# A change to a kernel

A Trainium2 kernel in raw Bass. Each change is traced through the code before it is run; then its result is given, and at the end why.

## The inputs

From the reference program:

~~~python
kernel_name = 'mk_xattn_seq_d1_seqx_r4_954da3'
~~~

The reference program's inputs, by name, type and shape:

~~~text
x: float32 [16, 112, 1024]
ctx_4096: float32 [16, 375, 1024]
L0_xattn_Wq: float32 [1024, 1024]
L0_xattn_Aq: float32 [1024, 16]
L0_xattn_Bq: float32 [16, 1024]
L0_xattn_Wk: float32 [1024, 256]
L0_xattn_Ak: float32 [1024, 16]
L0_xattn_Bk: float32 [16, 256]
L0_xattn_Wv: float32 [1024, 256]
L0_xattn_Av: float32 [1024, 16]
L0_xattn_Bv: float32 [16, 256]
L0_xattn_Wo: float32 [1024, 1024]
L0_xattn_Ao: float32 [1024, 16]
L0_xattn_Bo: float32 [16, 1024]
~~~

## The kernel

This version passes the check below. Parts that the changes do not touch are left out, as marked.

~~~python
from contextlib import ExitStack
import concourse.bass as bass
from concourse import mybir
ALU = mybir.AluOpType
ACT = mybir.ActivationFunctionType
AX = mybir.AxisListType
F32 = mybir.dt.float32
F32R = mybir.dt.float32r
B, NQ, H = 16, 112, 1024
NT = 375
NH, NKV, HD = 32, 8, 32
R = 16
LORA = 32.0 / 16.0
P = 128
KC = H // P
HALVES = 2
JH = NKV // HALVES
RH = NH // NKV
QH = RH * NQ
KVW = NKV * HD
TC = 3
TR = NT // TC
NTE = NT + 1
QG = 4
GROUPS = B // QG
SM = 1.0 / float(HD) ** 0.5
ROWS = B * NQ
OT = ROWS // P
BANK = 512
WBLK = H
assert TR * TC == NT and QH <= BANK and OT * P == ROWS and GROUPS * QG == B
STK = 3 * HD
NS = TC * JH
NN = JH * RH
STM = STK + 1
NAT = 0
STB = 2
TURN = 3
# ... lines 39 to 52 stand in the diff
COST = {"S": QH, "P": 4 * QH, "D": 4 * QH, "N": NTE, "M": 2 * NQ, "V": 3 * KVW, "T": 2 * NT, "K": 3 * NTE,
        "W": 2 * BANK, "O": 6 * BANK}
LAG = 2
OLAG = 4
def half_order(h, has):
    dense = []
    if h == 0:
        for k in range(KC):
            dense += [("V", t, k) for t in range(TC) if "V" in has]
            dense += [("T", k - LAG, 0)] if "T" in has and k >= LAG else []
    if h == 1:
        for k in range(KC):
            dense += [("K", 0, k)] if "K" in has else []
            dense += [("T", KC - LAG + k // 2, 0)] if "T" in has and k % 2 == 0 and k // 2 < LAG else []
        dense += [("K", 1, k) for k in range(KC) if "K" in has]
    for name, first in (("W0", 0), ("W1", 4), ("W2", 8)):
        if name in has:
# ... lines 70 to 76 stand in the diff
    for piece in dense:
        while plan and plan[0][2] * total <= at:
            order.append((plan[0][0], plan[0][1], 0))
            at += COST.get(plan.pop(0)[0], 0)
        order.append(piece)
        at += COST[piece[0]]
    order += [(kind, i, 0) for kind, i, _ in plan]
    assert "K" not in has or order.index(("K", 0, KC - 1)) < order.index(("E0", 0, 0))
    return order + [("E", 0, 0)]
def score_bank(i):
    return DEN if i in S_IN_DEN else STB
def at_least(eng, sem, n):
    if not isinstance(n, int) or n > 0:
        eng.wait_ge(sem, n)
def xattn_kernel(nc, x, ctxt, Wq, Aq, Bq, Wk, Ak, Bk, Wv, Av, Bv, Wo, Ao, Bo, out):
    stack = ExitStack()
    with stack:
# ... lines 94 to 101 left out
        def place(name, shape, dt, at):
            n = 4
            for s in shape[1:]:
                n *= s
            return nc.alloc_sbuf_tensor_at(name, shape, dt, offset=at), at + (n + 31) // 32 * 32
        r_small = region(512 + 128 + 128 + 2 * NQ * 4 + 512)
# ... lines 108 to 110 left out
        r_ct = region(2 * KC * QG * NQ * 4)
        r_cin = region(TC * H * 4)
        r_ks = region(2 * NKV * NTE * 4)
        r_v = region(2 * TC * KVW * 4)
        r_x = region(QG * H * 4 + 2 * QG * QH * 4)
        at = r_small
        ident, at = place("ident", [P, P], F32, at)
        ones, at = place("ones", [TR, HD], F32, at)
        maxima, at = place("maxima", [NQ, HALVES, JH * RH], F32, at)
        neg_max, at = place("neg_max", [JH * RH, HALVES, NQ], F32R, at)
        a_in, at = place("a_in", [P, KC, R], F32, at)
        a_dup, at = place("a_dup", [P, KC, 4, 32], F32, r_ab)
        b_in, at = place("b_in", [P, H], F32, at)
        wq_hi, at = place("wq_hi", [P, KC, H], F32R, r_w)
        wq_lo, at = place("wq_lo", [P, KC, H], F32R, at)
        at = r_w
        qst = [None, None]
        for par in range(2):
# ... lines 129 to 135 stand in the diff
        assert at <= r_kv
        wk_hi, at = place("wk_hi", [P, KC, KVW], F32R, r_kv)
        wk_lo, at = place("wk_lo", [P, KC, KVW], F32R, at)
        wv_hi, at = place("wv_hi", [P, KC, KVW], F32R, at)
        wv_lo, at = place("wv_lo", [P, KC, KVW], F32R, at)
        xt_hi, at = place("xt_hi", [P, KC, QG * NQ], F32R, r_ct)
        xt_lo, at = place("xt_lo", [P, KC, QG * NQ], F32R, at)
        ct_hi, at = place("ct_hi", [P, KC, NTE], F32R, r_ct)
        ct_lo, at = place("ct_lo", [P, KC, NTE], F32R, r_ct + KC * QG * NQ * 4)
        ctx_in, at = place("ctx_in", [TR, TC, H], F32, r_cin)
        wo_hi, at = place("wo_hi", [P, KC, H], F32R, r_kv)
        wo_lo, at = place("wo_lo", [P, KC, H], F32R, r_ct)
        assert at <= r_ks
        kst, v_sb = [None, None], [None, None]
        at = r_ks
        for par in range(2):
            kst[par], at = place(f"k_stack{par}", [P, NKV, NTE], F32R, at)
        at = r_v
        for par in range(2):
            v_sb[par], at = place(f"v{par}", [TR, TC, KVW], F32, at)
        x_in, at = place("x_in", [NQ, QG, H], F32, r_x)
        qev_hi, at = place("q_out_hi", [P, QG, RH, NQ], F32R, at)
        qev_lo, at = place("q_out_lo", [P, QG, RH, NQ], F32R, at)
        def staging(tag, at):
            raw = [None, None]
            wsum = [None, None]
            for par in range(2):
                raw[par], at = place(f"w_raw{tag}{par}", [P, WBLK], F32, at)
                wsum[par], at = place(f"w_sum{tag}{par}", [P, WBLK], F32, at)
            a_st, at = place(f"a_stack{tag}", [P, KC, P], F32R, at)
            b_st, at = place(f"b_stack{tag}", [P, H], F32R, at)
            return raw, wsum, a_st, b_st, at
        raw1, wsum1, ast1, bst1, at = staging("_qkv", r_ks)
# ... lines 169 to 184 stand in the diff
        ident_set = sem("ident_set")
        ones_row = sem("ones_row")
        ab_in = sem("ab_in")
        raw_in = [sem("raw_in0"), sem("raw_in1")]
        a_placed_pad = sem("a_pads")
        a_placed = sem("a_placed")
        a_turned = sem("a_turned")
# ... lines 192 to 216 left out
        q_in = [[sem(f"q_in{h}{par}") for par in range(2)] for h in range(HALVES)]
        nat_done = sem("nat_done")
        max_done = sem("max_done")
        m_turned = sem("m_turned")
        m_neg = sem("m_neg")
        m_in = [sem("m_in0"), sem("m_in1")]
        st_done = sem("st_done")
        exp_done = sem("exp_done")
# ... lines 225 to 235 stand in the diff
        o_added = sem("o_added")
        out_stored = [sem("out_stored0"), sem("out_stored1")]
        block = stack.enter_context(nc.Block())
        x_rows = x.rearrange("b q n -> (b q) n")
        out_rows = out.rearrange("b q n -> (b q) n")
        def ct_bank(b, k):
            return NAT + k % 2 if isinstance(b, int) and b == 0 else TURN
        def q_bank(g, c):
            first = isinstance(g, int) and g == 0 and c in (2, 3)
            return CTX + c % 2 if first else DENSE + c % 2
        def natural(w):
            return w.rearrange("(k p) n -> k p n", p=P)
        W_ALL = [
# ... lines 249 to 253 left out
        AB_LOADS = [16 * 5, 16 * 10, 16 * 15, 16 * (15 + NKV + 4)]
        RAW_LOADS = []
        for g in range(FIRST_BLOCK[4]):
            before = RAW_LOADS[g - 2] if g >= 2 else 0
            RAW_LOADS.append(before + 16 * (JH if g >= QKV_BLOCKS else 1))
# ... lines 259 to 262 left out
        def wait_lo(eng, g):
            eng.wait_ge(w_lo[lo_by_pool(g)], lo_count(g))
        def wait_qkv(eng):
            wait_lo(eng, QKV_BLOCKS - 1)
            wait_lo(eng, KC - 1)
        def w_block(w, n):
            if w == 0:
                return wq_hi[:, n, :], wq_lo[:, n, :]
            if w == W_O:
                return wo_hi[:, n, :], wo_lo[:, n, :]
# ... lines 273 to 289 stand in the diff
                W, A, Bm, width = W_ALL[w]
                if w:
                    sp.wait_ge(a_placed, w)
                    sp.wait_ge(b_lo, w)
                if w == W_O:
                    heads = A.rearrange("(g r d) e -> g d r e", g=NKV, r=RH)
                    for g in range(NKV):
                        half, j = g // JH, g % JH
                        sp.dma_start(a_in[j * HD:(j + 1) * HD, half * RH:(half + 1) * RH, :], heads[g]
                                     ).then_inc(ab_in, 16)
                else:
                    sp.dma_start(a_in[:, :, :], A.rearrange("(k p) r -> p k r", p=P)).then_inc(ab_in, 16)
                for quad in range(4):
                    sp.dma_start(b_in[32 * quad:32 * quad + R, 0:width], Bm).then_inc(ab_in, 16)
            def load_raw(w, n):
                W = W_ALL[w][0]
                g = FIRST_BLOCK[w] + n
                raw = raw2 if w == W_O else raw1
                if g >= 2:
                    sp.wait_ge(w_summed, g - 1)
                if w == W_O:
                    half, r = n // RH, n % RH
                    for j in range(JH):
                        row = ((half * JH + j) * RH + r) * HD
                        sp.dma_start(raw[g % 2][j * HD:(j + 1) * HD, :], W[row:row + HD, :]).then_inc(raw_in[g % 2], 16)
                elif w == 0:
                    sp.dma_start(raw[g % 2][:, :], W[n * P:(n + 1) * P, :]).then_inc(raw_in[g % 2], 16)
                else:
                    sp.dma_start(raw[g % 2][:, :].rearrange("p (k n) -> p k n", k=4),
                                 W[n * 4 * P:(n + 1) * 4 * P, :].rearrange("(k p) n -> p k n", p=P)
                                 ).then_inc(raw_in[g % 2], 16)
            def load_x(g):
                sp.dma_start(x_in[:, :, :], x[bass.ds(g * QG, QG), :, :].rearrange("b q n -> q b n")
                             ).then_inc(x_loaded, 16)
            def load_ctx(b):
                sp.dma_start(ctx_in[:, :, :],
                             ctxt[bass.ds(b, 1), :, :].rearrange("b (t p) n -> p (b t) n", p=TR)
                             ).then_inc(ctx_loaded, 16)
            sp.wait_ge(zeroed, 1)
# ... lines 329 to 337 left out
            def store_q(g, half):
                sp.wait_ge(q_lo_set, g * 2 * RH + (half + 1) * RH)
                for hl, t in ((0, qev_hi), (1, qev_lo)):
                    sp.dma_start(q_scr[hl, bass.ds(g * QG, QG), half, :, :].rearrange("b p n -> p b n"),
                                 t[:, :, :, :].bitcast(F32).rearrange("p b r q -> p b (r q)")
                                 ).then_inc(q_stored, 16)
            def next_x(g):
                sp.wait_ge(xt_turned, (g + 1) * KC)
# ... lines 346 to 354 left out
            with sp.Fori(1, GROUPS - 1) as g:
# ... lines 356 to 360 left out
            def load_q(pair, off, h):
                b = 2 * pair + off
                for n, hl in enumerate((0, 1, 0)):
                    sp.dma_start(qst[off % 2][32 * n:32 * n + HD, h * JH:(h + 1) * JH, :].bitcast(F32),
                                 q_scr[hl, bass.ds(b, 1), h, :, :].rearrange("b (j d) n -> d (b j) n", d=HD)
                                 ).then_inc(q_in[h][off % 2], 16)
            sp.wait_ge(q_stored, GROUPS * HALVES * 32)
            sp.wait_ge(q_done, GROUPS * 2 * RH)
            for off in range(2):
                for h in range(HALVES):
                    load_q(0, off, h)
            def store_attn(b, h):
# ... lines 373 to 390 stand in the diff
                sp.dma_start(out_rows[bass.ds(t * P, P), :], res[par][:, :]).then_inc(out_stored[par], 16)
            def step(pair, off, has):
# ... lines 393 to 405 stand in the diff
                        elif kind == "M":
                            sp.wait_ge(m_neg, 2 * (b + 1) + h + 1)
                            sp.dma_start(qst[(off + 1) % 2][STK:STM, h * JH:(h + 1) * JH, :].bitcast(F32)
                                         .rearrange("p j (r q) -> p (j r) q", r=RH),
                                         neg_max[:, h, :].bitcast(F32)).then_inc(m_in[h], 16)
                        elif kind == "W" and i + 1 in range(2, KC):
                            load_raw(W_O, i + 1)
                        elif kind == "E" and "Q" in has[h]:
                            sp.wait_ge(st_done, NS * (2 * b + h + 1))
                            load_q(pair, off + 2, h)
            def wo_factors():
# ... lines 417 to 430 stand in the diff
                sp.wait_ge(out_stored[par], 16 * (OT // 2))
        @block.gpsimd
        def _(pool):
            def pool_lo(w, n):
                g = FIRST_BLOCK[w] + n
                pool.wait_ge(w_hi, g + 1)
                hi, lo = w_block(w, n)
# ... lines 438 to 455 left out
            def step(pair, off, has):
                b = 2 * pair + off
                for h in range(HALVES):
                    n = 2 * b + h
                    for kind, i, k in half_order(h, has[h]):
                        if kind == "S" and i == 2 * JH - 1:
                            at_least(pool, den_done, n)
                            pool.wait_ge(exp_done, NS * n + 2 * JH)
                            pool.tensor_tensor(prob_sum[:, :, :], probs[:, 0, :, :], probs[:, 1, :, :], ALU.add
                                               ).then_inc(psum_added, 1)
                        elif kind == "S" and i == NS - 1:
                            pool.wait_ge(psum_added, 2 * n + 1)
                            pool.wait_ge(exp_done, NS * (n + 1))
                            pool.tensor_tensor(prob_sum[:, :, :], prob_sum[:, :, :], probs[:, 2, :, :], ALU.add
                                               ).then_inc(psum_added, 1)
                        elif kind == "W" and lo_by_pool(QKV_BLOCKS + i):
                            pool_lo(W_O, i)
            run_steps(pool, step, lambda: None)
        @block.tensor
        def _(pe):
# ... lines 476 to 480 left out
            def turn_a(w, bank):
# ... lines 482 to 484 left out
                for k in range(KC):
                    mm = pe.transpose(ps[:, bank + k // 4, (k % 4) * P:(k % 4 + 1) * P],
                                      a_dup[:, k, :, :].rearrange("p a r -> p (a r)"), ident[:, :])
                mm.then_inc(a_turned, 1)
            def fold(w, n, bank):
# ... lines 490 to 497 left out
                for m in range(2):
                    if width == H:
                        mm = pe.matmul(ps[:, bank + m, :], a_st[:, n, :], b_st[:, m * BANK:(m + 1) * BANK],
                                       start=True, stop=True)
                    else:
                        for k in range(2):
                            mm = pe.matmul(ps[:, bank + m, k * KVW:(k + 1) * KVW], a_st[:, 4 * n + 2 * m + k, :],
                                           b_st[:, 0:KVW], start=True, stop=True)
                mm.then_inc(folded, 1)
            def turn_x(g, k):
                if k == 0:
                    pe.wait_ge(x_loaded, 16 * g + 16)
                at_least(pe, xt_lo_set, g * KC + k - 1)
                for b in range(QG):
                    mm = pe.transpose(ps[:, NAT + k % 2, b * NQ:(b + 1) * NQ], x_in[:, b, k * P:(k + 1) * P],
                                      ident[0:NQ, 0:NQ])
                mm.then_inc(xt_turned, 1)
            def q_piece(g, c, k):
                cols = slice(c * P, (c + 1) * P)
                return mm3(ps[:, q_bank(g, c), 0:QG * NQ], wq_hi[:, k, cols], wq_lo[:, k, cols],
                           xt_hi[:, k, :], xt_lo[:, k, :], k == 0, k == KC - 1)
            def q_chunk(g, c):
                if c >= 1:
                    pe.wait_ge(q_lo_set, g * 2 * RH + c - 1)
                for k in range(KC):
# ... lines 523 to 525 left out
                    if c == 2 * RH - 1:
                        if k == KC - 1:
                            mm.then_inc(q_done, 1)
                        if isinstance(g, int) and g == GROUPS - 1:
# ... lines 530 to 534 left out
            def turn_ctx(b, k):
# ... lines 536 to 538 left out
                if bank != TURN:
                    at_least(pe, ct_lo_set, k - 1)
                elif k == 0:
                    pe.wait_ge(k_lo_set, NKV * b)
                else:
                    pe.wait_ge(ct_lo_set, b * KC + k)
                for t in range(TC):
                    mm = pe.transpose(ps[:, bank, t * TR:(t + 1) * TR], ctx_in[:, t, k * P:(k + 1) * P],
# ... lines 547 to 573 left out
            with pe.Fori(1, GROUPS - 1) as g:
# ... lines 575 to 582 left out
            def step(pair, off, has):
                b = 2 * pair + off
                cur, nxt = off % 2, (off + 1) % 2
                for h in range(HALVES):
                    n = 2 * b + h
                    m = 2 * (b + 1) + h
                    for kind, i, k in half_order(h, has[h]):
                        if kind == "V":
                            if k == 0 and i == 0:
                                at_least(pe, k_lo_set, NKV * (b + 1) + JH)
                            dst = ps[0:TR, VA + i // 2, (i % 2) * KVW:(i % 2 + 1) * KVW]
                            rows = slice(i * TR, (i + 1) * TR)
# ... lines 595 to 602 left out
                        elif kind == "T":
                            turn_ctx(b + 2, i)
                        elif kind == "K":
                            if k == 0:
                                at_least(pe, v_set, 2 * (b + 1) + 2)
# ... lines 608 to 611 left out
                            cols = slice(i * P, (i + 1) * P)
                            mm = mm3(ps[:, (VA, TURN)[i], 0:NTE], wk_hi[:, k, cols], wk_lo[:, k, cols],
                                     ct_hi[:, k, :], ct_lo[:, k, :], k == 0, k == KC - 1)
                            if k == KC - 1:
                                mm.then_inc(k_done, 1)
                        elif kind == "S":
                            if i == 0:
                                pe.wait_ge(m_in[h], 16 * (b + 1))
                            same = [s for s in range(i) if score_bank(s) == score_bank(i)]
# ... lines 621 to 627 stand in the diff
                                pe.wait_ge(a_lo, W_O + 1)
                            g, c = h * JH + i % JH, i // JH
                            pe.matmul(ps[0:TR, score_bank(i), 0:QH], kst[cur][0:STM, g, c * TR:(c + 1) * TR],
                                      qst[cur][0:STM, g, :], start=True, stop=True).then_inc(st_done, 1)
                        elif kind == "N":
                            if i == 0:
                                pe.wait_ge(q_in[h][nxt], 48 * (pair + (off + 1) // 2 + 1))
                                pe.wait_ge(k_lo_set, JH * (m + 1))
                                at_least(pe, m_neg, m)
                            at_least(pe, max_done, NN * m + i - 1)
                            g, rr = h * JH + i // RH, i % RH
                            mm = pe.matmul(ps[0:NQ, NAT + i % 2, 0:NTE], qst[nxt][0:STK, g, rr * NQ:(rr + 1) * NQ],
                                           kst[nxt][0:STK, g, :], start=True, stop=True)
                            mm.then_inc(nat_done, 1)
                        elif kind == "M":
                            pe.wait_ge(max_done, NN * (m + 1))
                            pe.transpose(ps[0:JH * RH, NAT, 0:NQ], maxima[:, h, :], ident[0:NQ, 0:NQ]
                                         ).then_inc(m_turned, 1)
                        elif kind == "P":
                            pe.wait_ge(exp_done, NS * n + JH * (i + 1))
                            if i == 0:
                                at_least(pe, attn_set, n)
                                pe.wait_ge(v_set, 2 * (b + 1))
                            for j in range(JH):
                                g = h * JH + j
                                mm = pe.matmul(ps[HD * j:HD * (j + 1), CTX, 0:QH],
                                               v_sb[cur][:, i, g * HD:(g + 1) * HD], probs[:, i, j, :],
                                               start=(i == 0), stop=(i == TC - 1))
                            mm.then_inc(pv_done, 1)
                        elif kind == "D":
                            denominators(n - 1)
                        elif kind == "W":
                            if i == 0:
                                pe.wait_ge(v_set, 2 * B)
                            fold(W_O, i, FOLD_O)
                        elif kind == "O":
                            if i == 0:
                                pe.wait_ge(at_lo_set, 1)
                                pe.wait_ge(m_neg, 2 * B)
# ... lines 667 to 669 left out
            def o_piece(par, m, k, bank):
                cols = slice(m * BANK, (m + 1) * BANK)
                return mm3(ps[:, bank + m, :], at_hi[par][:, k, :], at_lo[par][:, k, :],
                           wo_hi[:, k, cols], wo_lo[:, k, cols], k == 0, k == KC - 1)
            def denominators(n):
                pe.wait_ge(psum_added, 2 * n + 2)
                for j in range(JH):
                    mm = pe.matmul(ps[HD * j:HD * (j + 1), DEN, 0:QH], ones[:, :], prob_sum[:, j, :],
                                   start=True, stop=True)
                mm.then_inc(den_done, 1)
            def wo_factors():
                turn_a(W_O, CTX)
            run_steps(pe, step, wo_factors)
            denominators(2 * B - 1)
            def tile(pair, par):
                t = 2 * pair + par
                pe.wait_ge(at_lo_set, t + 1)
                for m in range(2):
                    at_least(pe, o_added, 2 * t + m - 1)
# ... lines 689 to 693 left out
            with pe.Fori(1, OT // 2) as pair:
# ... lines 695 to 697 left out
        def _(act):
            def ab_hi(w, bank):
# ... lines 700 to 702 left out
                at_least(act, folded, FIRST_BLOCK[w])
                act.activation(b_st[:, 0:width], b_in[:, 0:width], ACT.Copy).then_inc(b_hi, 1)
                act.wait_ge(a_turned, w + 1)
                act.activation(a_st[:, :, :].rearrange("p k n -> p (k n)"),
                               ps[:, bank:bank + 2, :].rearrange("p a n -> p (a n)"), ACT.Copy, scale=LORA
                               ).then_inc(a_hi, 1)
            def block_hi(w, n):
# ... lines 710 to 712 left out
                act.activation(hi, (wsum2 if w == W_O else wsum1)[g % 2][:, :], ACT.Copy).then_inc(w_hi, 1)
            def x_hi(g, k):
                act.wait_ge(xt_turned, g * KC + k + 1)
                act.activation(xt_hi[:, k, :], ps[:, NAT + k % 2, 0:QG * NQ], ACT.Copy).then_inc(xt_hi_set, 1)
            def q_hi(g, c):
                if c % RH == 0:
                    at_least(act, q_stored, 32 * (2 * g + c // RH))
                act.wait_ge(q_done, g * 2 * RH + c + 1)
                act.activation(qev_hi[:, :, c % RH, :],
                               ps[:, q_bank(g, c), 0:QG * NQ].rearrange("p (b q) -> p b q", b=QG), ACT.Copy
                               ).then_inc(q_hi_set, 1)
            def ctx_hi(b, k):
                act.wait_ge(ct_turned, b * KC + k + 1)
                act.activation(ct_hi[:, k, 0:NT], ps[:, ct_bank(b, k), 0:NT], ACT.Copy).then_inc(ct_hi_set, 1)
            def k_hi(b, par, half, j):
                act.wait_ge(k_done, 2 * b + half + 1)
                at_least(act, st_done, NS * (2 * (b - 2) + half + 1))
                for quad in range(2):
                    op = act.activation(kst[par][HD * quad:HD * (quad + 1), half * JH + j, :],
                                        ps[HD * j:HD * (j + 1), (VA, TURN)[half], 0:NTE], ACT.Copy)
# ... lines 733 to 751 left out
            with act.Fori(1, GROUPS - 1) as g:
# ... lines 753 to 762 left out
            def step(pair, off, has):
                b = 2 * pair + off
                cur, nxt = off % 2, (off + 1) % 2
                for h in range(HALVES):
                    n = 2 * b + h
                    m = 2 * (b + 1) + h
                    for kind, i, k in half_order(h, has[h]):
                        if kind == "V" and k == KC - 1 and i >= 1:
                            act.wait_ge(v_done, 2 * (b + 1) + i)
                            wide = 2 * KVW if i == 1 else KVW
                            c0 = 0 if i == 1 else 2
                            act.activation(v_sb[nxt][:, c0:i + 1, :].rearrange("p c n -> p (c n)"),
                                           ps[0:TR, VA + i // 2, 0:wide], ACT.Copy).then_inc(v_set, 1)
                        elif kind == "T":
                            ctx_hi(b + 2, i)
                        elif kind == "E0":
                            k_hi(b + 2, cur, 0, i)
                        elif kind == "E1":
                            k_hi(b + 1, nxt, 1, i)
                        elif kind == "S":
                            c, j = i // JH, i % JH
                            act.wait_ge(st_done, NS * n + i + 1)
                            at_least(act, pv_done, 3 * n + c - 2)
# ... lines 786 to 791 stand in the diff
                            act.activation(neg_max[:, h, :], ps[0:JH * RH, NAT, 0:NQ], ACT.Copy, scale=-1.0
                                           ).then_inc(m_neg, 1)
                        elif kind == "W":
# ... lines 795 to 810 stand in the diff
        @block.vector
        def _(dve):
            dve.memset(a_dup[:, :, :, :].rearrange("p k a r -> p (k a r)"), 0.0).then_inc(a_placed_pad, 1)
            dve.wait_ge(a_placed_pad, 1)
            def ab_place(w):
                dve.wait_ge(ab_in, AB_LOADS[w])
                at_least(dve, a_turned, w)
                for quad in range(4):
                    op = dve.tensor_copy(a_dup[:, :, quad, 0:R], a_in[:, :, :])
                op.then_inc(a_placed, 1)
            def ab_lo(w, bank):
# ... lines 822 to 827 left out
                for quad in (1, 3):
                    rows = slice(32 * quad, 32 * quad + 32)
                    st = a_st[rows, :, :].rearrange("p k n -> p (k n)")
                    op = dve.scalar_tensor_tensor(out=st, in0=ps[rows, bank:bank + 2, :].rearrange("p a n -> p (a n)"),
                                                  scalar=LORA, in1=st, op0=ALU.mult, op1=ALU.subtract)
                op.then_inc(a_lo, 1)
            def block_sum(w, n, bank):
# ... lines 835 to 840 left out
                if w == 0:
                    for m in range(2):
                        cols = slice(m * BANK, (m + 1) * BANK)
                        op = dve.tensor_tensor(
                            wsum[g % 2][:, cols].rearrange("p (r j d) -> p j r d", r=RH, j=JH),
                            ps[:, bank + m, :].rearrange("p (j r d) -> p j r d", j=JH, r=RH),
                            raw[g % 2][:, cols].rearrange("p (j r d) -> p j r d", j=JH, r=RH), ALU.add)
                else:
                    op = dve.tensor_tensor(wsum[g % 2][:, :], ps[:, bank:bank + 2, :].rearrange("p a n -> p (a n)"),
# ... lines 850 to 859 left out
            def x_lo(g, k):
                dve.wait_ge(xt_hi_set, g * KC + k + 1)
                dve.tensor_tensor(xt_lo[:, k, :], ps[:, NAT + k % 2, 0:QG * NQ], xt_hi[:, k, :], ALU.subtract
                                  ).then_inc(xt_lo_set, 1)
            def q_lo(g, c):
                dve.wait_ge(q_hi_set, g * 2 * RH + c + 1)
                dve.tensor_tensor(qev_lo[:, :, c % RH, :],
                                  ps[:, q_bank(g, c), 0:QG * NQ].rearrange("p (b q) -> p b q", b=QG),
                                  qev_hi[:, :, c % RH, :], ALU.subtract).then_inc(q_lo_set, 1)
            def ctx_lo(b, k):
                dve.wait_ge(ct_hi_set, b * KC + k + 1)
                dve.tensor_tensor(ct_lo[:, k, 0:NT], ps[:, ct_bank(b, k), 0:NT], ct_hi[:, k, 0:NT], ALU.subtract
                                  ).then_inc(ct_lo_set, 1)
            def k_lo(b, par, half, j):
                dve.wait_ge(k_hi_set, NKV * b + half * JH + j + 1)
                dve.tensor_tensor(kst[par][2 * HD:3 * HD, half * JH + j, :],
                                  ps[HD * j:HD * (j + 1), (VA, TURN)[half], 0:NTE],
                                  kst[par][0:HD, half * JH + j, :], ALU.subtract).then_inc(k_lo_set, 1)
# ... lines 878 to 904 left out
            with dve.Fori(1, GROUPS - 1) as g:
                for c in range(2 * RH - 1):
                    q_lo(g, c)
                for k in range(KC):
                    x_lo(g + 1, k)
                q_lo(g, 2 * RH - 1)
            for c in range(2 * RH - 1):
                q_lo(GROUPS - 1, c)
            for k in range(KC):
# ... lines 914 to 930 stand in the diff
                for h in range(HALVES):
                    n = 2 * b + h
                    m = 2 * (b + 1) + h
                    for kind, i, k in half_order(h, has[h]):
                        if kind == "T":
                            ctx_lo(b + 2, i)
                        elif kind == "E0":
                            k_lo(b + 2, cur, 0, i)
                        elif kind == "E1":
                            k_lo(b + 1, (off + 1) % 2, 1, i)
                        elif kind == "N":
# ... lines 942 to 959 stand in the diff
                                  ).then_inc(at_lo_set, 1)
            def add_residual(pair, par):
                t = 2 * pair + par
                dve.wait_ge(res_in[par], 16 * (pair + 1))
                for m in range(2):
                    dve.wait_ge(o_done, 2 * t + m + 1)
                    part = res[par][:, m * BANK:(m + 1) * BANK]
                    bank = NAT if isinstance(pair, int) and t == 0 else DENSE
                    dve.tensor_tensor(part, ps[:, bank + m, :], part, ALU.add).then_inc(o_added, 1)
# ... lines 969 to 984 stand in the diff
                add_residual(OT // 2 - 1, par)
_INS = ['x', 'ctx_4096', 'L0_xattn_Wq', 'L0_xattn_Aq', 'L0_xattn_Bq', 'L0_xattn_Wk', 'L0_xattn_Ak', 'L0_xattn_Bk',
        'L0_xattn_Wv', 'L0_xattn_Av', 'L0_xattn_Bv', 'L0_xattn_Wo', 'L0_xattn_Ao', 'L0_xattn_Bo']
_OUTS = [((B, NQ, H), 'float32')]
def kernel(**inputs):
    import numpy as _np
    import concourse.bacc as _bacc
# ... lines 992 to 995 left out
    for name in _INS:
        a = _np.ascontiguousarray(inputs[name])
        arrays[f"in_{name}_dram"] = a
        args.append(nc.dram_tensor(f"in_{name}_dram", a.shape, _mybir.dt.from_np(a.dtype), kind="ExternalInput").ap())
    for i, (shape, dtype) in enumerate(_OUTS):
        dt = _mybir.dt.from_np(_np.dtype(dtype))
        args.append(nc.dram_tensor(f"out_{i}_dram", shape, dt, kind="ExternalOutput").ap())
# ... lines 1003 to 1005 left out
~~~

## The check

Each version is built for the chip and then run in the instruction-level simulator with its race detector on. The run must end, and the outputs must be finite and agree with the reference within bounds. A version can fail by a data race, a semaphore race, a deadlock, NaN or inf, wrong values, a read of memory that it has not written, or a refusal by the build. The simulator fills memory that was never written with NaN and refuses most reads of bytes that still belong to an earlier tile.

## Change 1, to the kernel above

~~~diff
--- before.py
+++ after.py
@@ -39,14 +39,14 @@
 VA, VB = 4, 5
 CTX = 6
 DEN = 7
-S_IN_DEN = (5, 7, 9, 11)
+S_IN_DEN = (3, 5, 7, 9, 11)
 FOLD = 2
 FOLD_O = 4
 DENSE = 4
 PLAN = sorted(
     [("S", i, 0.01 + 0.07 * i) for i in range(TC * JH)]
-    + [("P", 0, 0.38), ("P", 1, 0.60), ("P", 2, 0.94), ("D", 0, 0.05)]
-    + [("R", 0, 0.09), ("R", 1, 0.15), ("R", 2, 0.21), ("R", 3, 0.27), ("A", 0, 0.34)]
+    + [("P", 0, 0.31), ("P", 1, 0.59), ("P", 2, 0.94), ("A", 0, 0.04), ("D", 0, 0.05)]
+    + [("G1", 0, 0.20), ("G2", 0, 0.45), ("G3", 0, 0.50)]
     + [("N", i, 0.03 + 0.052 * i) for i in range(JH * RH)] + [("M", 0, 0.90)]
     + [("E0", j, 0.62 + 0.08 * j) for j in range(JH)] + [("E1", j, 0.03 + 0.06 * j) for j in range(JH)],
     key=lambda item: item[2])
@@ -70,7 +70,7 @@
             for n in range(first, first + 4):
                 dense += [("W", n, 0)] if n < KC else []
                 dense += [("O", n - OLAG, 0)] if OLAG <= n < KC + OLAG else []
-    need = {"S": "A", "P": "A", "D": "D", "R": "D", "A": "D", "N": "N", "M": "N", "E0": "K", "E1": "E1"}
+    need = {"S": "A", "P": "A", "D": "D", "A": "D", "G1": "G", "G2": "G", "G3": "G", "N": "N", "M": "N", "E0": "K", "E1": "E1"}
     plan = [item for item in PLAN if need[item[0]] in has]
     order, at = [], 0
     total = sum(COST.get(piece[0], 0) for piece in dense + plan)
@@ -129,7 +129,9 @@
             qst[par], at = place(f"q_stack{par}", [P, NKV, QH], F32R, at)
         probs, at = place("probs", [TR, TC, JH, QH], F32, at)
         prob_sum, at = place("prob_sum", [TR, JH, QH], F32, at)
-        inv_den, at = place("inv_den", [P, QH], F32, at)
+        den_sb, at = place("denominators", [P, QH], F32, at)
+        den_rows, at = place("den_rows", [NH, NQ], F32, at)
+        inv_rows, at = place("inv_rows", [NH, NQ], F32, at)
         attn = [None, None]
         for h in range(HALVES):
             attn[h], at = place(f"attn{h}", [P, RH, NQ], F32, at)
@@ -169,16 +171,19 @@
         assert at <= r_x
         raw2, wsum2, ast2, bst2, at = staging("_o", r_x)
         assert at <= top[0]
-        at_raw, at_hi, at_lo, res = [None, None], [None, None], [None, None], [None, None]
+        at_raw, at_hi, at_lo, inv, res = ([None, None] for _ in range(5))
         for par in range(2):
             at = r_w + par * NKV * QH * 4
             at_raw[par], at = place(f"attn_rows{par}", [P, KC, P], F32, at)
             at_hi[par], at = place(f"attn_hi{par}", [P, KC, P], F32R, at)
             at_lo[par], at = place(f"attn_lo{par}", [P, KC, P], F32R, at)
             res[par], at = place(f"residual{par}", [P, H], F32, r_ks + par * NKV * NTE * 4)
+            inv[par], at = place(f"inv_tile{par}", [P, KC, P], F32, at)
         ps = stack.enter_context(nc.psum_tensor("ps", [P, 8, BANK], F32))
         q_scr = nc.dram_tensor("q_scratch", [2, B, HALVES, P, QH], F32, kind="Internal").ap()
         at_scr = nc.dram_tensor("attn_scratch", [P, KC, ROWS], F32, kind="Internal").ap()
+        den_scr = nc.dram_tensor("den_scratch", [NH, ROWS], F32, kind="Internal").ap()
+        inv_scr = nc.dram_tensor("inv_scratch", [NH, ROWS], F32, kind="Internal").ap()
         def sem(name):
             return stack.enter_context(nc.semaphore(name))
         zeroed = sem("zeroed")
@@ -225,11 +230,17 @@
         pv_done = sem("pv_done")
         psum_added = sem("prob_sums")
         den_done = sem("den_done")
+        den_copied = sem("den_copied")
+        den_stored = sem("den_stored")
+        den_in = sem("den_in")
         inv_set = sem("inv_set")
+        inv_stored = sem("inv_stored")
         attn_set = sem("attn_set")
         attn_stored = [sem("attn_stored0"), sem("attn_stored1")]
         at_in = [sem("at_in0"), sem("at_in1")]
         res_in = [sem("res_in0"), sem("res_in1")]
+        inv_in = [sem("inv_in0"), sem("inv_in1")]
+        at_normal = sem("at_normal")
         at_hi_set = sem("at_hi_set")
         at_lo_set = sem("at_lo_set")
         o_done = sem("o_done")
@@ -273,17 +284,27 @@
             hi, lo = (wk_hi, wk_lo) if w == 1 else (wv_hi, wv_lo)
             return (t[:, 4 * n:4 * n + 4, :].rearrange("p k n -> p (k n)") for t in (hi, lo))
         def run_steps(eng, step, wo_factors):
-            full = ({"A", "D", "V", "T", "N", "Q", "E1"}, {"A", "D", "T", "K", "C", "N", "Q"})
+            full = ({"A", "D", "V", "T", "N", "Q", "E1"}, {"A", "D", "G", "T", "K", "C", "N", "Q"})
             step(-1, 0, (set(), {"K", "C"}))
             step(-1, 1, ({"V", "T", "N", "E1"}, {"T", "K", "C", "N"}))
             wo_factors()
-            step(0, 0, (full[0] - {"D"}, full[1]))
+            step(0, 0, (full[0] - {"D"}, full[1] - {"G"}))
             with eng.Fori(0, (B - 4) // 2) as pair:
                 step(pair, 1, full)
                 step(pair, 2, full)
             step(B // 2 - 2, 1, (full[0], full[1] - {"C"}))
-            step(B // 2 - 1, 0, ({"A", "D", "V", "N", "E1"}, {"A", "D", "N", "W0"}))
-            step(B // 2 - 1, 1, ({"A", "D", "W1"}, {"A", "D", "W2"}))
+            step(B // 2 - 1, 0, ({"A", "D", "V", "N", "E1"}, {"A", "D", "G", "N", "W0"}))
+            step(B // 2 - 1, 1, ({"A", "D", "W1"}, {"A", "D", "G", "W2"}))
+        def store_den(eng, n, b, h):
+            eng.wait_ge(den_copied, n + 1)
+            eng.dma_start(den_scr[h * NN:(h + 1) * NN, bass.ds(b * NQ, NQ)].rearrange("(j r) q -> j r q", j=JH),
+                          den_sb[0:P:HD, :].rearrange("j (r q) -> j r q", r=RH)).then_inc(den_stored, 16)
+        def load_den(eng, b):
+            eng.wait_ge(den_stored, 16 * (2 * b + 2))
+            eng.dma_start(den_rows[:, :], den_scr[:, bass.ds(b * NQ, NQ)]).then_inc(den_in, 16)
+        def store_inv(eng, b):
+            eng.wait_ge(inv_set, b + 1)
+            eng.dma_start(inv_scr[:, bass.ds(b * NQ, NQ)], inv_rows[:, :]).then_inc(inv_stored, 16)
         @block.sync
         def _(sp):
             def load_ab(w):
@@ -373,18 +394,28 @@
                 sp.wait_ge(attn_set, 2 * b + h + 1)
                 sp.dma_start(at_scr[:, h * RH:(h + 1) * RH, bass.ds(b * NQ, NQ)], attn[h][:, :, :]
                              ).then_inc(attn_stored[h], 16)
-            def load_tile(pair, par, first=False):
+            def load_inv(t, par):
+                heads = inv_scr.rearrange("(h j r) n -> j h r n", h=HALVES, j=JH)
+                for j in range(JH):
+                    for h in range(HALVES):
+                        sp.dma_start(inv[par][j * HD:(j + 1) * HD, h * RH:(h + 1) * RH, :],
+                                     heads[j, h, :, bass.ds(t * P, P)].partition_broadcast(HD)
+                                     ).then_inc(inv_in[par], 16)
+            def load_attn(pair, par):
                 t = 2 * pair + par
-                if first:
+                if isinstance(pair, int) and pair == 0:
                     sp.wait_ge(st_done, 2 * NS * (B - 1 + par))
                     for h in range(HALVES):
                         sp.wait_ge(attn_stored[h], 16 * 3)
+                    sp.wait_ge(inv_stored, 16 * 3)
                 else:
                     sp.wait_ge(at_lo_set, t - 1)
                 sp.dma_start(at_raw[par][:, :, :], at_scr[:, :, bass.ds(t * P, P)]).then_inc(at_in[par], 16)
-                if not first:
+                load_inv(t, par)
+            def load_residual(pair, par):
+                if not isinstance(pair, int) or pair > 0:
                     sp.wait_ge(out_stored[par], 16 * pair)
-                sp.dma_start(res[par][:, :], x_rows[bass.ds(t * P, P), :]).then_inc(res_in[par], 16)
+                sp.dma_start(res[par][:, :], x_rows[bass.ds((2 * pair + par) * P, P), :]).then_inc(res_in[par], 16)
             def store_tile(pair, par):
                 t = 2 * pair + par
                 sp.wait_ge(o_added, 2 * t + 2)
@@ -393,13 +424,17 @@
                 b = 2 * pair + off
                 for h in range(HALVES):
                     if "W1" in has[h]:
-                        load_tile(0, 0, True)
+                        load_attn(0, 0)
+                        load_residual(0, 0)
                     for kind, i, k in half_order(h, has[h]):
                         if kind == "A":
-                            if h == 0:
-                                store_attn(b - 1, 1)
-                            else:
-                                store_attn(b, 0)
+                            store_attn(b - 1 + h, 1 - h)
+                        elif kind == "D":
+                            store_den(sp, 2 * b + h - 1, b - 1 + h, 1 - h)
+                        elif kind == "G1":
+                            load_den(sp, b - 1)
+                        elif kind == "G3":
+                            store_inv(sp, b - 1)
                         elif kind == "K" and i == 1 and k == 0 and "C" in has[h]:
                             sp.wait_ge(ct_turned, (b + 3) * KC)
                             load_ctx(b + 3)
@@ -417,14 +452,23 @@
                 load_raw(W_O, 0)
                 load_raw(W_O, 1)
             run_steps(sp, step, wo_factors)
-            load_tile(0, 1, True)
+            load_attn(0, 1)
+            load_residual(0, 1)
             store_attn(B - 1, 1)
             for h in range(HALVES):
                 sp.wait_ge(attn_stored[h], 16 * B)
-            with sp.Fori(0, OT // 2 - 1) as pair:
+            sp.wait_ge(inv_stored, 16 * (B - 1))
+            with sp.Fori(0, OT // 2 - 2) as pair:
                 for par in range(2):
+                    load_attn(pair + 1, par)
                     store_tile(pair, par)
-                    load_tile(pair + 1, par)
+                    load_residual(pair + 1, par)
+            for par in range(2):
+                if par == 1:
+                    sp.wait_ge(inv_stored, 16 * B)
+                load_attn(OT // 2 - 1, par)
+                store_tile(OT // 2 - 2, par)
+                load_residual(OT // 2 - 1, par)
             for par in range(2):
                 store_tile(OT // 2 - 1, par)
             for par in range(2):
@@ -621,7 +665,7 @@
                             if i == 0:
                                 at_least(pe, exp_done, NS * n - 1)
                             elif i == S_IN_DEN[0]:
-                                at_least(pe, inv_set, RH * n)
+                                at_least(pe, den_copied, n)
                             else:
                                 pe.wait_ge(exp_done, NS * n + same[-1] + 1)
                             if i == S_IN_DEN[0] and isinstance(n, int) and n == 0:
@@ -786,6 +830,8 @@
                             at_least(act, psum_added, 2 * n - (1 if c < 2 else 0))
                             act.activation(probs[:, c, j, :], ps[0:TR, score_bank(i), 0:QH], ACT.Exp, scale=SM
                                            ).then_inc(exp_done, 1)
+                        elif kind == "D":
+                            copy_den(n - 1)
                         elif kind == "M":
                             act.wait_ge(m_turned, m + 1)
                             at_least(act, m_in[h], 16 * (b + 1))
@@ -795,16 +841,24 @@
                             block_hi(W_O, i)
                         elif kind == "O" and i == 0:
                             split(0, 0)
+            def copy_den(n):
+                act.wait_ge(den_done, n + 1)
+                at_least(act, den_stored, 16 * n)
+                act.activation(den_sb[:, :], ps[:, DEN, 0:QH], ACT.Copy).then_inc(den_copied, 1)
             def split(pair, par):
                 t = 2 * pair + par
-                act.wait_ge(at_in[par], 16 * (pair + 1))
+                act.wait_ge(at_normal, t + 1)
                 at_least(act, o_done, 2 * (t - 1))
                 act.activation(at_hi[par][:, :, :], at_raw[par][:, :, :], ACT.Copy).then_inc(at_hi_set, 1)
             def wo_factors():
                 act.wait_ge(q_stored, GROUPS * HALVES * 32)
                 ab_hi(W_O, CTX)
             run_steps(act, step, wo_factors)
+            copy_den(2 * B - 1)
+            store_den(act, 2 * B - 1, B - 1, 1)
             split(0, 1)
+            load_den(act, B - 1)
+            store_inv(act, B - 1)
             with act.Fori(1, OT // 2) as pair:
                 split(pair, 0)
                 split(pair, 1)
@@ -914,17 +968,15 @@
                 ctx_lo(0, k)
             q_lo(GROUPS - 1, 2 * RH - 1)
             ab_place(W_O)
-            def invert(n, r):
-                if r == 0:
-                    dve.wait_ge(den_done, n + 1)
-                cols = slice(r * NQ, (r + 1) * NQ)
-                dve.reciprocal(inv_den[:, cols], ps[:, DEN, cols]).then_inc(inv_set, 1)
-            def normalise(b, n, h):
-                dve.wait_ge(inv_set, RH * (n + 1))
-                dve.wait_ge(pv_done, 3 * (n + 1))
+            def invert(b):
+                dve.wait_ge(den_in, 16 * (b + 1))
+                at_least(dve, inv_stored, 16 * b)
+                dve.reciprocal(inv_rows[:, :], den_rows[:, :]).then_inc(inv_set, 1)
+            def copy_attn(b, n, h):
+                dve.wait_ge(pv_done, TC * (n + 1))
                 at_least(dve, attn_stored[h], 16 * b)
-                dve.tensor_tensor(attn[h][:, :, :].rearrange("p r q -> p (r q)"), ps[:, CTX, 0:QH], inv_den[:, :],
-                                  ALU.mult).then_inc(attn_set, 1)
+                dve.tensor_copy(attn[h][:, :, :].rearrange("p r q -> p (r q)"), ps[:, CTX, 0:QH]
+                                ).then_inc(attn_set, 1)
             def step(pair, off, has):
                 b = 2 * pair + off
                 cur = off % 2
@@ -942,18 +994,21 @@
                             dve.wait_ge(nat_done, NN * m + i + 1)
                             dve.tensor_reduce(maxima[:, h, i:i + 1], ps[0:NQ, NAT + i % 2, 0:NT], AX.X,
                                               ALU.max).then_inc(max_done, 1)
-                        elif kind == "R":
-                            invert(n - 1, i)
+                        elif kind == "G2":
+                            invert(b - 1)
                         elif kind == "A":
-                            if h == 0:
-                                normalise(b - 1, n - 1, 1)
-                            else:
-                                normalise(b, n - 1, 0)
+                            copy_attn(b - 1 + h, n - 1, 1 - h)
                         elif kind == "W":
                             block_sum(W_O, i, FOLD_O)
                             block_lo(W_O, i)
                         elif kind == "O" and i == 0:
+                            normalise(0, 0)
                             split(0, 0)
+            def normalise(pair, par):
+                dve.wait_ge(at_in[par], 16 * (pair + 1))
+                dve.wait_ge(inv_in[par], 16 * NKV * (pair + 1))
+                dve.tensor_tensor(at_raw[par][:, :, :], at_raw[par][:, :, :], inv[par][:, :, :], ALU.mult
+                                  ).then_inc(at_normal, 1)
             def split(pair, par):
                 dve.wait_ge(at_hi_set, 2 * pair + par + 1)
                 dve.tensor_tensor(at_lo[par][:, :, :], at_raw[par][:, :, :], at_hi[par][:, :, :], ALU.subtract
@@ -969,16 +1024,17 @@
             def wo_factors():
                 ab_lo(W_O, CTX)
             run_steps(dve, step, wo_factors)
-            for r in range(RH):
-                invert(2 * B - 1, r)
-            normalise(B - 1, 2 * B - 1, 1)
+            copy_attn(B - 1, 2 * B - 1, 1)
+            normalise(0, 1)
             split(0, 1)
-            add_residual(0, 0)
-            split(1, 0)
-            add_residual(0, 1)
-            split(1, 1)
+            invert(B - 1)
+            for par in range(2):
+                normalise(1, par)
+                add_residual(0, par)
+                split(1, par)
             with dve.Fori(1, OT // 2 - 1) as pair:
                 for par in range(2):
+                    normalise(pair + 1, par)
                     add_residual(pair, par)
                     split(pair + 1, par)
             for par in range(2):
~~~

### Trace

1. Hunks in order.
- Constants: index 3 joins `S_IN_DEN`. In `PLAN`, `A` moves to 0.04, `P0` to 0.31 and `P1` to 0.59. `R` goes, and `G1`, `G2`, `G3` come in at 0.20, 0.45, 0.50. The `need` table follows.
- SBUF in r_w: `inv_den` becomes `den_sb`, `den_rows`, `inv_rows`. An `inv[par]` tile follows each residual in r_ks.
- DRAM: `den_scr` and `inv_scr`. New semaphores: `den_copied`, `den_stored`, `den_in`, `inv_stored`, `inv_in`, `at_normal`.
- `run_steps` sets gain `G`; helpers `store_den`, `load_den`, `store_inv` appear.
- SP: `load_tile` splits into `load_inv`, `load_attn`, `load_residual`; the tail is reordered.
- PE: the first DEN score waits on `den_copied`.
- ACT: `copy_den`; `split` waits on `at_normal`; three DMAs go at the tail.
- DVE: `invert(b)`, `copy_attn` and per-tile `normalise`.

2. Space. In r_w: qst 2 x 14336 = 28672, probs 21504, prob_sum 7168, den_sb 1792, den_rows 448, inv_rows 448, attn 2 x 1792 = 3584. The sum is 63616. `wq_hi` and `wq_lo` at r_w take 65536, and the old sum was 62720. The region line is left out, but a region that holds those two tiles has 1920 bytes over, so `assert at <= r_kv` holds. In r_ks the stride is 8*376*4 = 12032, against residual 4096 + inv 4096 = 8192, which fits.

3. Is `inv[0]` laid over a live `k_stack0`? `load_attn(0, 0)` waits for `st_done` 2*12*15 = 360, so all scores of batches 0..14 are done. Batch 15 uses k_stack1, and the naturals taken at b=14 also use `kst[nxt]` = k_stack1. `inv[1]` waits for 384, every score. `load_residual` has no such wait of its own but is issued behind `load_attn` on SP, after that wait has passed. Free in both cases.

4. Does index 3 in DEN collide with the denominators? In half n, `D` (0.05) comes before S3 (0.22). `denominators(n-1)` waits for `psum_added` 2n, which Pool raises after `exp_done` 12n, so S11 of half n-1 has been read. `copy_den(n-1)` raises `den_copied` to n, and S3 waits for n. S5 then waits for `exp_done` 12n+4 through `same = [3]`. S0 uses STB, whose last user is index 10: `12n - 1` covers indices 0..10. S4 waits for exponent 2. At n=0 the count is 0, but `a_lo` of W_O guards banks 6 and 7 at S3, and S3 still comes before P0 (0.31). PE, ACT and DVE never meet in bank 7.

5. CTX: can P0 overwrite unread values? `copy_attn` of n-1 waits for `pv_done` 3n and raises `attn_set` to n; P0 waits for `attn_set` n. `attn[1-h]` is guarded by `attn_stored[1-h]` 16*(b-1+h), exactly the number of earlier stores of that half. P0 also needs `exp_done` 12n+4, met by S0..S3, all ahead of it. P1 at 0.59 needs S7, planned at 0.50.

6. The denominator chain. `den_copied` after `copy_den(n)` is n+1, and `store_den` waits for n+1. For h=0 the arguments are n=2b-1, batch b-1, half 1; for h=1, n=2b, batch b, half 0. Both are right. `copy_den(n)` waits for `den_stored` 16n before overwriting den_sb.
Could `load_den`'s wait for 32b be met by increments of a younger store, the hazard the Trainium skill describes on its DMA page for two transfers sharing a semaphore? In half 2b+1, store 2b is already issued when G1 comes. But it was issued after `den_copied` 2b+1, and `copy_den(2b)` had itself waited for `den_stored` 32b. Only one store is ever in flight, so no mixing arises.

7. den_rows and inv_rows. `load_den(b-1)` overwrites den_rows; its last reader is `invert(b-2)`. On SP, `store_inv(b-2)` waited for `inv_set` b-1 earlier in program order. `invert(b)` waits for `inv_stored` 16b before overwriting inv_rows.
Tail: ACT's `load_den(act, B-1)` has no `inv_set` wait. What orders it behind `invert(14)`? ACT's `split(0, 1)` stands in front with `at_normal` 2. That increment is on DVE's `normalise(0, 1)`, which follows `invert(14)` in the same queue; the Trainium skill's PSUM page calls the VectorE queue strict FIFO. So the old read has ended.

8. Counts of G. The sets give G at b=1..12 (loop, pairs 0..5), 13, 14 and 15, hence batches 0..14 on SP. ACT does batch 15: `den_stored` 512, `den_in` 256, `inv_set` 16, `inv_stored` 256. All agree with `invert(15)`.

9. Layout. `denominators` fills 32 equal rows per j, so `den_sb[0:P:HD, :]` takes one row each: [4, 4, 112] into rows h*16 + j*4 + r. A DMA takes the partition from dim 0, so the step of 32 there is in the right place. `load_inv` reads `(h j r)` and writes partitions j*32.., columns h*4+r, which matches `at_scr`. The broadcast gives [32, 4, 128] on both sides; a source may repeat. The DVE `reciprocal` works on [32, 112] fp32 in SBUF; `normalise` multiplies two SBUF tiles both starting at partition 0. Nothing illegal. Values stay linear in the row, so scaling after PV gives the same result.

10. Tile tail. OT = 14. Tiles 0 and 1 end at row 255, within batches 0..2: waits 48. SP loop pairs 0..4 load tiles 2..11, rows up to 1535, inside batch 13. Tile 12 ends at 1663, batch 14; tile 13 reaches batch 15 and has `inv_stored` 256 in front. `load_attn` of t waits for `at_lo_set` t-1, so at_raw and inv of tile t-2 are spent. `inv_in` grows by 8*16 = 128 per tile, as `16 * NKV * (pair + 1)` asks, and all eight of the previous set have landed by then.

11. Deadlock at the end? DVE: `copy_attn`, `normalise(0,1)`, `split(0,1)`, `invert(15)`, `normalise(1,0)`, `add_residual(0,0)`. ACT supplies `at_hi_set` 2 before its `load_den`, so `invert(15)` gets den_in. SP issues `load_attn(1,0)` (needs `at_lo_set` 1) before `store_tile(0,0)`, so `normalise(1,0)` is fed before `o_added` is needed. DVE's loop 1..5 normalises pairs 2..6, matching SP's loads. `O` index 0 falls in the W1 half, whose start issues `load_attn(0, 0)`; DVE normalises there and ACT waits for `at_normal` 1. No cycle.

12. Inside the halves every engine walks the same `half_order`; each new wait names a piece earlier in it or the same piece on another engine. The K-before-E0 assertion: the K half totals about 38300, with K0 ending near 0.55 against E0 at 0.62. It holds.

13. Weighing: no fault found. The riskiest access is ACT's late overwrite of den_rows, closed by `act.wait_ge(at_normal, t + 1)` in `split(0, 1)`. Remaining doubt lies with the broadcast DMA's form and the left-out lines. The forecast is a pass.

Verdict before the run: it passes the check (chance of passing: 84 in 100).

### Result

The version passed the check.

## Why change 1 passed

A near version deadlocked:

~~~text
DeadlockException: Deadlock detected!
simulate(): machine quiescent with 40 timeline(s) still parked — deadlock:
  core 0 I-4263: parked on SemWait { wait: SyncWait { sync_type: semaphore, id: 168, ant_name: Some("o_added"), wait_mode: sem_ge_imm, wait_value: Some(1), wait_reg: None }, receive_overhead_ns: 29 }
  core 0 I-4280: parked on DeviceAc
~~~

From that version to this one (the hunks that bear on the fault; 5 others are left out):

~~~diff
--- before.py
+++ after.py
@@ -402,7 +402,7 @@
                                      heads[j, h, :, bass.ds(t * P, P)].partition_broadcast(HD)
                                      ).then_inc(inv_in[par], 16)
-            def load_tile(pair, par, first=False):
+            def load_attn(pair, par):
                 t = 2 * pair + par
-                if first:
+                if isinstance(pair, int) and pair == 0:
                     sp.wait_ge(st_done, 2 * NS * (B - 1 + par))
                     for h in range(HALVES):
@@ -413,7 +413,8 @@
                 sp.dma_start(at_raw[par][:, :, :], at_scr[:, :, bass.ds(t * P, P)]).then_inc(at_in[par], 16)
                 load_inv(t, par)
-                if not first:
+            def load_residual(pair, par):
+                if not isinstance(pair, int) or pair > 0:
                     sp.wait_ge(out_stored[par], 16 * pair)
-                sp.dma_start(res[par][:, :], x_rows[bass.ds(t * P, P), :]).then_inc(res_in[par], 16)
+                sp.dma_start(res[par][:, :], x_rows[bass.ds((2 * pair + par) * P, P), :]).then_inc(res_in[par], 16)
             def store_tile(pair, par):
                 t = 2 * pair + par
@@ -458,11 +461,13 @@
             with sp.Fori(0, OT // 2 - 2) as pair:
                 for par in range(2):
+                    load_attn(pair + 1, par)
                     store_tile(pair, par)
-                    load_tile(pair + 1, par)
+                    load_residual(pair + 1, par)
             for par in range(2):
-                store_tile(OT // 2 - 2, par)
                 if par == 1:
                     sp.wait_ge(inv_stored, 16 * B)
-                load_tile(OT // 2 - 1, par)
+                load_attn(OT // 2 - 1, par)
+                store_tile(OT // 2 - 2, par)
+                load_residual(OT // 2 - 1, par)
             for par in range(2):
                 store_tile(OT // 2 - 1, par)
~~~

The place most likely to break is the output tail. DVE runs `normalise(1, par)` before `add_residual(0, par)`, so tile 2 must be loaded before tile 0's residual is added. `normalise(1, 0)` waits for `at_in[0]` 32 and `inv_in[0]` 256, both raised by SP's `load_attn(1, 0)`. That load needs only `at_lo_set` 1, and SP issues `load_attn(pair + 1, par)` ahead of `store_tile(pair, par)`, so DVE can go on.

The near version put `store_tile(pair, par)` first, then `load_tile(pair + 1, par)`. There SP waits at `o_added` 2 for tile 0, DVE waits for a load standing behind that wait, and DVE's own `add_residual` is the only source of `o_added`: a cycle. The message shows a wait on `o_added` for value 1. That is likely PE's `at_least(pe, o_added, 2 * t + m - 1)` at t=1, m=0, stuck behind the same cycle; the rest of the message is cut.

The split into `load_attn` and `load_residual` is needed too: the residual reuses `res[par]` and must still wait for `out_stored`, which follows the store.

The rule comes from the code: a load must not stand behind a wait that its consumer satisfies later. The message confirms a deadlock on that semaphore.

On a chip. No chip run of this version is shown, and a pass in the simulator leaves that open.

The trace in hindsight. The forecast was right. Step 11 decided it: it set `load_attn(1,0)`, needing `at_lo_set` 1, before `store_tile(0,0)` and followed the loop to pair 6. Recounts agree: 63616 bytes in r_w, 360 and 384 for `st_done`, 512, 256 and 256 for `den_stored`, `den_in` and `inv_stored`, 128 per tile for `inv_in`, and 38332 against "about 38300". Step 13 named the ACT overwrite of den_rows as riskiest, while the near version broke at the order closed in step 11. Step 2 leaned on a left-out region line. The pass settles, for the simulator, the broadcast form and the left-out lines that step 13 left open.

To carry over. When a consumer is moved one tile ahead of the step that frees the previous tile, check that the queue issuing its load does so before any wait which that consumer's later work must satisfy.
